# A change to a kernel

A Trainium2 kernel in raw Bass. Each change is traced through the code before it is run; then its result is given, and at the end why.

## The inputs

The reference program's inputs, by name, type and shape:

~~~text
x: float32 [32, 128, 128]
cond_1024: float32 [32, 128]
L0_cond_W: float32 [128, 256]
L0_cond_b: float32 [128]
L0_cond_alpha: float32 [128]
L0_attn_Wq: float32 [128, 128]
L0_attn_bq: float32 [128]
L0_attn_Wk: float32 [128, 128]
L0_attn_bk: float32 [128]
L0_attn_Wv: float32 [128, 128]
L0_attn_bv: float32 [128]
L0_attn_Wo: float32 [128, 128]
L0_attn_bo: float32 [128]
L0_attn_rel_k_emb: float32 [257, 8]
L0_attn_rel_v_emb: float32 [257, 8]
L0_cond2_Wx: float32 [128, 128]
L0_cond2_Wh: float32 [128, 128]
L0_cond2_b: float32 [128]
L0_ffn_router_w: float32 [8, 128]
L0_ffn_expert_w1: float32 [8, 512, 128]
L0_ffn_expert_b1: float32 [8, 512]
L0_ffn_expert_w2: float32 [8, 128, 512]
L0_ffn_expert_b2: float32 [8, 128]
~~~

## The kernel

This version passes the check below. Parts that the changes do not touch are left out, as marked.

~~~python
from contextlib import ExitStack
import concourse.bass as bass
from concourse import mybir
F32 = mybir.dt.float32
U32 = mybir.dt.uint32
I32 = mybir.dt.int32
ALU = mybir.AluOpType
ACT = mybir.ActivationFunctionType
AX = mybir.AxisListType
P = 128
B = 32
T = 128
D = 128
H = 16
DH = D // H
QUAD = 4
NHG = H // QUAD
BANK = 512
E = 8
FF = 512
FC = FF // P
TC = BANK // B
NCH = T // TC
JT = BANK // P
GB = 4
NG = B // GB
N = B * T
NT = N // P
CAP = N + P
NS = 71
NULL = NS - 2 * N // P
# ... lines 32 to 34 left out
def build(nc, a):
    with ExitStack() as ctx:
        def sb(name, shape, dt=F32):
            return ctx.enter_context(nc.sbuf_tensor(name, shape, dt))
        def sem(name):
            return ctx.enter_context(nc.semaphore(name))
        s2_dram = nc.dram_tensor("s2_scratch", (H * B, T, T), F32).ap()
        ident = sb("ident", [P, P])
        q_all = sb("q_all", [P, B, T])
        wz, wh = sb("wz", [P, D]), sb("wh", [P, D])
        wq, wk, wv, wo = (sb(n, [P, D]) for n in ("wq", "wk", "wv", "wo"))
        wx2, wh2 = sb("wx2", [P, D]), sb("wh2", [P, D])
        cols = sb("cols", [P, 6])
# ... lines 48 to 50 left out
        k_all = sb("k_all", [P, B, T])
        wod, wf = sb("wod", [P, D]), sb("wf", [P, D])
        bias2 = sb("bias2", [P, 1])
# ... lines 54 to 56 left out
        TOT = hs[:].rearrange("p t b -> p (t b)").rearrange("p (b h d) -> p b h d", h=H, d=DH)
        att = ctx.enter_context(ExitStack())
        def sba(name, shape, dt=F32):
            return att.enter_context(nc.sbuf_tensor(name, shape, dt))
        kb_home = sb("kb_home", [P, 2, QUAD * QUAD * T])
        KB = [kb_home[:, i].rearrange("p (h b t) -> p h b t", h=QUAD, b=QUAD) for i in range(2)]
        HH = H // 2
        RING = 4
        s2t = [sba(f"s2t{i}", [P, HH, T]) for i in range(RING)]
# ... lines 66 to 68 left out
        def sbs(name, shape, dt=F32):
            return scan.enter_context(nc.sbuf_tensor(name, shape, dt))
# ... lines 71 to 75 left out
        mask = sbs("mask", [P, QUAD])
        RK = sbs("RK", [P, REL])
        QD = [sbs(f"QD{i}", [P, QUAD, QUAD, B]) for i in range(3)]
        SETS = 4
        stage = [sbs(f"s2stage{i}", [P, NHG, QUAD, T]) for i in range(SETS)]
        banks = ctx.enter_context(nc.psum_tensor("banks", [P, 8 * BANK], F32))
        ps = [banks[:, i * BANK:(i + 1) * BANK] for i in range(8)]
# ... lines 83 to 87 left out
        s_late = sem("attention_weights_loaded")
# ... lines 89 to 93 left out
        s_qps = sem("query_sums_ready")
        s_kps = sem("key_sums_ready")
        s_qd = sem("query_blocks_ready")
        s_qf = sem("queries_copied")
        s_kf = sem("keys_copied")
        s_s2 = sem("relative_scores_ready")
        s_s2c = sem("relative_scores_copied")
        s_s2w = [sem(f"relative_scores_written{i}") for i in range(SETS)]
# ... lines 102 to 108 stand in the diff
        s_wf = sem("fused_weights_ready")
        s_wfc = sem("fused_weights_copied")
        s2_out = s2_dram.rearrange("(g n) q k -> n g q k", g=NHG)
        VG = B // 4
        parts = ((0, 1), (1, 3), (3, 4))
# ... lines 114 to 119 stand in the diff
        def relk_window(j, t):
            return RK[32 * j:32 * j + 32, T - 1 - t:2 * T - 1 - t]
        def load_keys(sp, g):
# ... lines 123 to 132 stand in the diff
            mm.then_inc(s_vps, 1)
        def copy_values(dve, g, bank):
            dve.wait_ge(s_vps, g + 1)
            dve.tensor_tensor(V9[:, 4 * g:4 * g + 4, :, 0:DH], ps[bank][:].rearrange("p (b h d) -> p b h d", b=4, d=DH),
                              bv_bc[:].rearrange("p (h d) -> p h d", d=DH).unsqueeze(1).broadcast_to([P, 4, H, DH]),
# ... lines 138 to 146 stand in the diff
                sp.dma_start(xT1[:, QUAD:TC, :], a["xT"][:, QUAD:TC, :]).then_inc(s_x[0], 16)
                sp.dma_start(xz[0][:, QUAD:], a["xz"][:, QUAD:TC]).then_inc(s_xz[0], 16)
                sp.dma_start(RK[:], a["rk"]).then_inc(s_att_in, 16)
                for dst, src in ((mask[:], a["mask"]), (wq[:], a["wq"]), (wk[:], a["wk"])):
                    sp.dma_start(dst, src).then_inc(s_att_in, 16)
                sp.dma_start(xT1[:, TC:, :], a["xT"][:, TC:, :]).then_inc(s_x[1], 16)
                sp.dma_start(xz[1][:], a["xz"][:, TC:2 * TC]).then_inc(s_xz[1], 16)
                win = bass.AP(a["relv"].tensor, 0, [[DH, P], [1, T * DH]])
                sp.dma_start(relv[:].rearrange("p q d -> p (q d)"), win).then_inc(s_late, 16)
# ... lines 156 to 179 stand in the diff
                        at = slice(32 * c, 32 * c + 32)
                        mm = pe.matmul(ps[bank][at, lo:hi], w[:, at], moving, start=first, stop=last,
                                       tile_position=(0, 32 * c), skip_group_check=True)
                    return mm
                def project(w, bank, G):
# ... lines 185 to 189 left out
                def query_sums(G):
                    if G == 0:
                        pe.wait_ge(s_att_in, 16 * 4)
                    else:
                        pe.wait_ge(s_qf, G)
                    project(wq, 2, G).then_inc(s_qps, 1)
                def key_sums(G):
                    if G:
                        pe.wait_ge(s_kf, G)
                    project(wk, 3, G).then_inc(s_kps, 1)
                def scores(t):
# ... lines 201 to 210 stand in the diff
                                       QD[G % 3][32 * j:32 * j + 32, tl].rearrange("p h b -> p (h b)"),
                                       relk_window(j, t), start=True, stop=True, tile_position=(32 * j, 0))
                    if tl == QUAD - 1:
                        mm.then_inc(s_s2, 1)
                input_sums(0)
                for t in range(T):
# ... lines 217 to 223 left out
                    if k == 0 and SG + 1 < NQ:
                        input_sums(SG + 1)
                    if G >= 0 and k in (1, 2):
                        scores(QUAD * G + 2 * k - 2)
# ... lines 228 to 253 stand in the diff
                act.preload_act_table_set("sigmoid_and_others")
                act.wait_ge(s_scan_in, 16 * SCAN_IN)
                act.wait_ge(s_leak, 1)
                act.activation(gl[:, :, 1], h0[:], ACT.Copy, scale=leak[:, 0:1])
                def copy_keys(G):
                    act.wait_ge(s_kps, G + 1)
                    act.activation(k_all[:, :, quad(G)].rearrange("p b t -> p t b"),
                                   ps[3][:, 0:QUAD * B].rearrange("p (t b) -> p t b", b=B), ACT.Identity,
                                   bias=cols[:, 3:4]).then_inc(s_kf, 1)
                for t in range(T):
                    SG, k = t // QUAD, t % QUAD
                    act.wait_ge(s_gpre, t + 1)
                    act.activation(gl[:, :, 0], ps[SG % 2][:, k * B:(k + 1) * B], ACT.Sigmoid, bias=cols[:, 0:1])\
                       .then_inc(s_gate, 1)
                    act.wait_ge(s_pre, t + 1)
                    act.activation(hs[:, t, :], pre[:, :, 1], ACT.Tanh).then_inc(s_h, 1)
                    if t + 1 < T:
                        act.wait_ge(s_h, t + 1)
# ... lines 272 to 294 stand in the diff
                    sums = ps[2][:, 0:QUAD * B].rearrange("p (t b) -> p t b", b=B)
                    dve.wait_ge(s_qps, G + 1)
                    dve.tensor_scalar(q_all[:, :, quad(G)].rearrange("p b t -> p t b"), sums, cols[:, 2:3], None,
                                      ALU.add).then_inc(s_qf, 1)
                def copy_scores(G, x):
                    if x == 0:
                        dve.wait_ge(s_s2, G + 1)
                        if G >= SETS:
                            dve.wait_ge(s_s2w[G % SETS], 16 * (G // SETS))
                    lo, hi = parts[x]
                    dve.tensor_copy(stage[G % SETS][:, lo:hi].rearrange("p g q k -> p (g q k)"),
                                    banks[:, (4 + lo) * BANK:(4 + hi) * BANK]).then_inc(s_s2c, 1)
                for t in range(T):
# ... lines 308 to 320 left out
                    if k == 0 and G >= 1:
                        copy_scores(G - 1, 2)
# ... lines 323 to 349 stand in the diff
                pool.wait_ge(s_att_in, 16 * 4)
                def block_queries(G):
# ... lines 352 to 358 stand in the diff
                        op = pool.tensor_scalar(QD[G % 3][:, :, h, :], q_all[:, :, quad(G)].rearrange("p b t -> p t b"),
                                                mask[:, h:h + 1], None, ALU.mult)
# ... lines 361 to 366 stand in the diff
                at = slice(32 * c, 32 * c + 32)
                mm = pe.matmul(ps[bank][at, lo:hi], w[:, at], moving, start=first, stop=last,
                               tile_position=(0, 32 * c), skip_group_check=True)
            return mm
        def inputs_of_scan2(pe, m, w, columns, lo, n, first):
# ... lines 372 to 381 left out
        with ExitStack() as st4:
            def sb4(name, shape, dt=F32):
                return st4.enter_context(nc.sbuf_tensor(name, shape, dt))
            UG = 2 * GB
            NU = NG * UG
# ... lines 387 to 391 left out
            JOB_AT = (1, 2, 3, 4)
            PIECE_AT = (5, 6, 8, 9)
# ... lines 394 to 399 stand in the diff
            PT = [sb4(f"PT{i}", [P, GBH // 2, T // 2 + 1, 2, 2]) for i in range(2)]
            sc = [sb4(f"sc{i}", [P, HH, T]) for i in range(RING)]
            mx = [sb4(f"mx{i}", [P, HH]) for i in range(RING)]
            w1e = sb4("w1e", [P, BANK])
# ... lines 404 to 411 left out
            s_add = sem("scores_summed_and_maxima_ready")
            s_sub = sem("maxima_subtracted")
            s_tr = sem("scores_transposed")
            s_exp = sem("numerators_ready")
            s_zero = sem("product_bank_cleared")
            s_w1 = sem("value_products_ready")
            s_w2 = sem("relative_value_products_ready")
            s_e6 = sem("product_bank_copied")
# ... lines 420 to 441 left out
            def pieces_before(S):
                return sum(UG * (g + 1) + x < S for g in range(NG - 1)
                           for x in (PIECE_AT if g < NG - 2 else LAST_PIECE_AT))
# ... lines 445 to 453 stand in the diff
                            load_keys(sp, U // UG + 1)
# ... lines 455 to 461 stand in the diff
                    sp.wait_ge(s_xb, 16 * len(XT_AT))
# ... lines 463 to 468 stand in the diff
                                           mx[U % RING][:].unsqueeze(2).broadcast_to([P, HH, T]), ALU.subtract)\
                            .then_inc(s_sub, 1)
                    def add_value(b):
                        if b == 0:
                            pool.wait_ge(s_tot, 2)
                        pool.wait_ge(s_wn, b + 1)
                        pool.wait_ge(s_acc2, pieces_before(2 * b + 4))
                        pool.tensor_tensor(TOT[:, b], TOT[:, b], wn[b % 2][:], ALU.add).then_inc(s_acc1, 1)
                    def add_relative(p, values, n=None, held=None):
                        n = p if n is None else n
                        held = w2q[p % 2] if held is None else held
                        to = TOT[:, n % 2 * H:(n % 2 + 1) * H, n // 2, :]
                        turned = held[:, :, 0:DH]
                        pool.wait_ge(s_w2t, p + 1)
                        pool.wait_ge(s_rec, n + 1)
                        pool.tensor_tensor(turned, turned, rec[:, n * H:(n + 1) * H].unsqueeze(2)
                                           .broadcast_to([P, H, DH]), ALU.mult).then_inc(s_w2n, 1)
                        pool.wait_ge(s_w2n, p + 1)
                        pool.wait_ge(s_acc1, values)
                        pool.tensor_tensor(to, to, turned, ALU.add).then_inc(s_acc2, 1)
                    def clear(i):
                        at = slice(i * B // 2, (i + 1) * B // 2)
                        pool.memset(TOT[:, at], 0.0).then_inc(s_tot, 1)
                    for U in range(LEAD):
                        shift(U)
# ... lines 494 to 503 stand in the diff
                            add_relative(n, min((S - 4) // 2 + 1, B))
                    for i in range(GB - 1):
# ... lines 506 to 515 stand in the diff
                            mm = pe.matmul(ps[j][:], q_all[32 * j:32 * j + 32, b, :],
                                           KB[g % 2][32 * j:32 * j + 32, :, b % GB, :], start=True, stop=True,
                                           tile_position=(32 * j, 0))
                            if j % 2:
# ... lines 520 to 525 stand in the diff
                            blocked = ps[4 + x][:].rearrange("p (a q h x) -> p a h q x", a=2, h=2, x=2)
                            for j in range(4):
                                mm = pe.transpose(blocked[:, j // 2, j % 2], sc[U % RING][:, 4 * x + j, :], ident[:])
                            mm.then_inc(s_tr, 1)
                    def value_product(b):
                        S = 2 * b + 2
                        if b % GB == 0:
                            pe.wait_ge(s_vf, b // GB + 1)
                        if b == 0:
                            pe.wait_ge(s_zero, 1)
# ... lines 536 to 538 left out
                        for h in range(H):
                            i, j = h // QJ, h % QJ
                            bh = b % GB * H + h
                            mm = pe.matmul(ps[6][32 * j:32 * j + DH + 1, i * T:(i + 1) * T], V9[:, b, h, :],
                                           PT[b // GB % 2][:, bh // 2, 0:T // 2, bh % 2, :], start=True, stop=True,
                                           tile_position=(0, 32 * j))
                        mm.then_inc(s_w1, 1)
                    def relative_product(g, k, bank):
                        for ql in range(k * QPJ, (k + 1) * QPJ):
                            for j in range(QJ):
                                q = QL * j + ql
                                mm = pe.matmul(ps[bank][32 * j:32 * j + DH, ql % QPJ * GBH:(ql % QPJ + 1) * GBH],
                                               relv[:, T - 1 - q, :], PT[g % 2][:, :, q // 2, :, q % 2],
                                               start=True, stop=True, tile_position=(0, 32 * j))
                        mm.then_inc(s_w2, 1)
                    def turn_values(b):
                        pe.wait_ge(s_e6, w1_copied(b))
                        if b == 0:
                            pe.wait_ge(s_vf, VG)
                        else:
                            pe.wait_ge(s_wn, b)
                            pe.wait_ge(s_e7, relative_jobs(2 * b + 3, 0))
# ... lines 561 to 568 stand in the diff
                        if (S + LEAD) % 2 == 0 and S + LEAD < NU:
# ... lines 570 to 578 stand in the diff
                            value_product((S - 2) // 2)
                        if 1 <= g < NG and s in JOB_AT:
                            if s % 2:
# ... lines 582 to 585 left out
                    pe.wait_ge(s_add, NU)
# ... lines 587 to 590 left out
                    pe.wait_ge(s_exp, 2 * NU)
# ... lines 592 to 597 left out
                    for c in range(NG):
# ... lines 599 to 606 left out
                        for j in range(GB):
                            mm = pe.transpose(turned[:, j], TOT[:, GB * c + j].rearrange("p h d -> p (h d)"), ident[:])
                        mm.then_inc(s_tt, 1)
                    pe.wait_ge(s_otd, NG // 2)
                    pe.wait_ge(s_ot, NG // 2)
# ... lines 612 to 622 stand in the diff
                            op = dve.tensor_tensor_reduce(out=sc[r][:, h, :],
                                                          in0=ps[2 * (U % 2) + h // 4][:, h % 4 * T:(h % 4 + 1) * T],
                                                          in1=s2t[r][:, h, :], scale=1.0, scalar=LOWEST, op0=ALU.add,
                                                          op1=ALU.max, accum_out=mx[r][:, h:h + 1])
                        op.then_inc(s_add, 1)
                    def normalise_values(b):
                        turned = ps[7][:].rearrange("p (h r) -> p h r", r=32)
                        at = rec[:, b * H:(b + 1) * H].unsqueeze(2)
                        dve.wait_ge(s_w1t, b + 1)
                        dve.reciprocal(at, turned[:, :, DH:DH + 1]).then_inc(s_rec, 1)
# ... lines 633 to 637 left out
                    def turn_relative(n):
                        if n >= 2:
                            dve.wait_ge(s_acc2, n - 1)
                        dve.transpose(w2q[n % 2][:].rearrange("p h r -> p (h r)"),
                                      w2e[:, n % GB * H:(n % GB + 1) * H, :].rearrange("p h q -> p (h q)"))\
                            .then_inc(s_w2t, 1)
# ... lines 644 to 650 stand in the diff
                            normalise_values((S - 4) // 2)
                        if S + LEAD < NU:
# ... lines 653 to 660 stand in the diff
                    dve.wait_ge(s_w2, JOBS * NG)
                    products = banks[:, 0:JOBS * BANK].rearrange("p (q n) -> p n q", n=GBH)
                    for i in range(GB):
                        if i < 2:
                            dve.wait_ge(s_acc2, B - GB - 1 + i)
                        n = LAST[i]
                        dve.transpose(last_turned[i][:], products[:, n % GB * H:(n % GB + 1) * H, :]).then_inc(s_w2t, 1)
# ... lines 668 to 674 left out
                    to = TOT[:, n % 2 * H:(n % 2 + 1) * H, n // 2, :]
                    dve.tensor_tensor(to, to, held, ALU.add).then_inc(s_accd, 1)
                    for c in range(1, NG, 2):
                        dve.wait_ge(s_tt, c + 1)
                        dve.tensor_copy(OT[:, :, GB * c:GB * (c + 1)], ps[TOT_BANKS[c]][:].rearrange("p (t b) -> p t b", b=GB))\
# ... lines 680 to 687 stand in the diff
                        for x in range(2):
                            act.wait_ge(s_tr, 2 * U + x + 1)
                            act.activation(pairs[:, 2 * (2 * u + x):2 * (2 * u + x) + 2],
                                           ps[4 + x][:].rearrange("p (a r) -> p a r", a=2), ACT.Exp,
                                           scale=DH ** -0.5).then_inc(s_exp, 1)
                    def copy_relative(g, k, bank, done):
                        act.wait_ge(s_w2, JOBS * g + k + 1)
                        if k == 0 and g >= 1:
                            act.wait_ge(s_w2t, GB * g)
                        act.activation(w2e[:, :, k * QPJ:(k + 1) * QPJ],
                                       ps[bank][:].rearrange("p (q n) -> p n q", n=GBH), ACT.Copy).then_inc(done, 1)
                    for S in range(NU + 1):
                        g, s = S // UG, S % UG
                        if S < NU:
                            numerators(S)
                        if S >= 2 and S % 2 == 0:
                            b = (S - 2) // 2
                            act.wait_ge(s_w1, b + 1)
                            if b:
                                act.wait_ge(s_w1t, b)
                            act.activation(w1e[:], ps[6][:], ACT.Copy).then_inc(s_e6, 1)
                        if 1 <= g < NG and s in JOB_AT:
                            copy_relative(g - 1, JOB_AT.index(s), 6 if s % 2 else 7, s_e6 if s % 2 else s_e7)
                    for c in range(0, NG, 2):
                        act.wait_ge(s_tt, c + 1)
                        act.activation(OT[:, :, GB * c:GB * (c + 1)], ps[TOT_BANKS[c]][:].rearrange("p (t b) -> p t b", b=GB),
                                       ACT.Copy).then_inc(s_ot, 1)
# ... lines 715 to 717 left out
        yg_dram = nc.dram_tensor("expert_outputs", (2 * N + (E + NULL) * P, D), F32).ap()
# ... lines 719 to 785 left out
        RX = 8
# ... lines 787 to 801 left out
        yr = [sb(f"yr{i}", [P, D + 1]) for i in range(RX)]
# ... lines 803 to 807 left out
        s_ys = [sem(f"tile_outputs_scattered{i}") for i in range(RX)]
# ... lines 809 to 814 left out
        s_yr = sem("tile_outputs_ready")
        s_w2r = sem("second_weights_ready")
        s_tpass = sem("gpsimd_tile_wait_passed")
# ... lines 818 to 853 left out
        with nc.Block() as block:
# ... lines 855 to 1030 left out
            def _(act):
# ... lines 1032 to 1048 left out
                def gelu(k, s):
                    act.wait_ge(s_up, s + 3)
                    act.wait_ge(s_dn, s + 1)
                    for f in range(FC):
                        op = act.activation(hid[k % 2][:, f, :], ps[2 + k % 2][:, f * P:(f + 1) * P], ACT.Gelu,
                                            bias=w1b[k % 2][:, FF + f:FF + f + 1])
# ... lines 1055 to 1074 left out
                for k in range(RX):
                    act.wait_ge(s_ys[k], 16 * (NS // RX + (k < NS % RX)))
                act.wait_ge(s_sum, NCH - RY)
                for i in range(2):
                    half = slice(i * JT // 2, (i + 1) * JT // 2)
                    act.dma_start(yb[(NCH - 1) % RY][:, 1, half], yin[NCH - 1, 1][:, half]).then_inc(s_last[i], 16)
            @block.gpsimd
            def _(pool):
                pool.wait_ge(s_rin, 16)
                pool.memset(ones[:], 1.0)
                pool.memset(pad[:, :, 0:D], 0.0)
                pool.tensor_copy(pad[:, :, D].bitcast(U32), padid[:]).then_inc(s_pad, 1)
                def step(m, scan_on, route_on):
                    if not route_on:
                        return
                    if not scan_on:
                        return
                    c = m - 1
                    pool.wait_ge(s_slot, c + 2)
                    for k in range(2 * JT):
                        if scatter_step(c, k) < T:
                            pool.wait_ge(s_h2, scatter_step(c, k) + 1)
                            scatter(c, k)
                def scatter(c, k):
                    o = c % 2
                    pool.indirect_dma_start(xg_dram, bass.IndirectOffsetOnAxis(slotu[o][:, k:k + 1], 0),
# ... lines 1101 to 1116 stand in the diff
                dve.sem_inc(s_slot, 1)
                dve.wait_ge(s_rin, 16)
                dve.wait_ge(s_pad, 1)
                for i, at in enumerate((E, SEG)):
# ... lines 1121 to 1123 left out
                def add_rows(m):
                    at = x1r[:, m * JT:(m + 1) * JT, :]
                    dve.tensor_tensor(at, at, bo_bc[:].unsqueeze(1).broadcast_to([P, JT, D]), ALU.add).then_inc(s_bo, 1)
                    dve.wait_ge(s_y, m + 1)
                    dve.wait_ge(s_bo, m + 1)
                    dve.tensor_tensor(at, ps[6 - m % 2][:].rearrange("p (j d) -> p j d", d=D), at, ALU.add).then_inc(s_x1r, 1)
# ... lines 1130 to 1138 left out
                def tile_values(i):
                    tlink(dve.tensor_reduce(value[:], jumps[i][:], AX.X, ALU.add))
                    dve.tensor_tensor(spread[:], ident[:].unsqueeze(1).broadcast_to([P, 2, P]),
                                      value[:].unsqueeze(2).broadcast_to([P, 2, P]), ALU.mult).then_inc(s_val, 1)
# ... lines 1143 to 1383 left out
        "mask": np.tile(np.eye(QUAD, dtype=np.float32), (P // QUAD, 1)),
# ... lines 1385 to 1409 left out
~~~

## The check

Each version is built for the chip and then run in the instruction-level simulator with its race detector on. The run must end, and the outputs must be finite and agree with the reference within bounds. A version can fail by a data race, a semaphore race, a deadlock, NaN or inf, wrong values, a read of memory that it has not written, or a refusal by the build. The simulator fills memory that was never written with NaN and refuses most reads of bytes that still belong to an earlier tile.

## Change 1, to the kernel above

~~~diff
--- before.py
+++ after.py
@@ -102,7 +102,13 @@
         s_kz = sem("key_blocks_cleared")
         s_kb = [sem(f"key_blocks_loaded{i}") for i in range(2)]
         s_s2l = [sem(f"relative_scores_loaded{i}") for i in range(RING)]
-        s_s2e = sem("last_relative_scores_copied")
+        s_tail = sem("last_relative_scores_ready")
+        s_first = sem("last_first_quads_copied")
+        s_second = sem("last_second_quad_copied")
+        s_others = sem("last_other_quads_copied")
+        s_head = sem("last_first_quads_written")
+        s_rest = sem("last_other_quads_written")
+        s_kb0 = sem("first_key_blocks_ready")
         s_vps = sem("value_sums_ready")
         s_vf = sem("values_copied")
         s_qe = sem("last_query_blocks_ready")
@@ -114,6 +120,8 @@
         PARTS = len(parts)
         NQ = T // QUAD
         LATE = 9
+        EARLY = 2
+        QE = T - QUAD * SETS
         SCAN_IN = 5
         def state(t):
             return hs[:, t, :] if t >= 0 else h0[:]
@@ -123,10 +131,10 @@
             for h in range(QUAD):
                 sp.dma_start(KB[g % 2][h::QUAD, h], k_all[h::QUAD, 4 * g:4 * g + 4, :]).then_inc(s_kb[g % 2], 16)
         s2_in = s2_dram.rearrange("(h p r) q k -> q h p r k", h=H, r=2)
-        def load_relative(sp, U):
+        def load_relative(sp, U, lo=0, hi=T):
             b, half = U // 2, U % 2
-            src = s2_in[:, b % H:b % H + 1, half * HH:(half + 1) * HH, b // H:b // H + 1, :]
-            sp.dma_start(s2t[U % RING][:], src.rearrange("q a p r k -> q (a p r) k")).then_inc(s_s2l[U % RING], 16)
+            src = s2_in[lo:hi, b % H:b % H + 1, half * HH:(half + 1) * HH, b // H:b // H + 1, :]
+            sp.dma_start(s2t[U % RING][lo:hi], src.rearrange("q a p r k -> q (a p r) k")).then_inc(s_s2l[U % RING], 16)
         def values(pe, g, bank):
             for j in range(4):
                 mm = pe.matmul(ps[bank][:, j * D:(j + 1) * D], hs[:, :, 4 * g + j], wv[:], start=True, stop=True)
@@ -138,9 +146,8 @@
                               ALU.add).then_inc(s_vf, 1)
         def quad(G):
             return slice(QUAD * G, QUAD * G + QUAD)
-        with nc.Block() as block:
-            @block.sync
-            def _(sp):
+        if True:
+            def scan_sync(sp):
                 sp.dma_start(xT1[:, 0:QUAD, :], a["xT"][:, 0:QUAD, :]).then_inc(s_scan_in, 16)
                 for dst, src in ((wh[:], a["wh"]), (cols[:], a["cols"])):
                     sp.dma_start(dst, src).then_inc(s_scan_in, 16)
@@ -156,24 +163,46 @@
                 for dst, src in ((wv[:], a["wv"]), (wo[:], a["wo"]), (wx2[:], a["wx2"]), (wh2[:], a["wh2"]),
                                  (wod[:], a["wod"]), (hc[:], a["condT"]), (ident[:], a["ident"]), (bv_bc[:], a["bv"].partition_broadcast(P))):
                     sp.dma_start(dst, src).then_inc(s_late, 16)
-                for G in range(NQ):
+                for G in range(NQ - 3):
                     m = (G + 1) // QUAD
                     if (G + 1) % QUAD == 0 and 1 <= m < NCH - 1:
                         sp.wait_ge(s_pre, m * TC)
                         sp.dma_start(xz[(m + 1) % 2][:], a["xz"][:, (m + 1) * TC:(m + 2) * TC])\
                           .then_inc(s_xz[(m + 1) % 2], 16)
-                    if G < NQ - 2:
-                        sp.wait_ge(s_s2c, PARTS * (G + 1))
-                    else:
-                        sp.wait_ge(s_s2e, 2 * (G - NQ + 3))
+                    sp.wait_ge(s_s2c, PARTS * (G + 1))
                     sp.dma_start(s2_out[:, :, quad(G), :], stage[G % SETS][:]).then_inc(s_s2w[G % SETS], 16)
+                def write_head(G):
+                    sp.dma_start(s2_out[:, 0:1, quad(G), :], stage[G % SETS][:, 0:1]).then_inc(s_head, 16)
+                def write_rest(G):
+                    sp.dma_start(s2_out[:, 1:, quad(G), :], stage[G % SETS][:, 1:]).then_inc(s_rest, 16)
                 for s in range(SETS):
-                    sp.wait_ge(s_s2w[s], 16 * (NQ // SETS))
-                for U in range(RING // 2):
+                    sp.wait_ge(s_s2w[s], 16 * (NQ // SETS - 1))
+                load_relative(sp, 0, 0, QE)
+                sp.wait_ge(s_s2c, PARTS * (NQ - 3) + 1)
+                write_head(NQ - 3)
+                load_relative(sp, 1, 0, QE)
+                sp.wait_ge(s_first, 1)
+                write_head(NQ - 2)
+                sp.wait_ge(s_first, 2)
+                write_head(NQ - 1)
+                sp.wait_ge(s_s2w[0], 16 * (NQ // SETS))
+                sp.wait_ge(s_head, 16 * (SETS - 1))
+                for U in range(EARLY):
+                    load_relative(sp, U, QE, T)
+                for U in range(EARLY, RING):
                     load_relative(sp, U)
+                sp.wait_ge(s_s2c, PARTS * (NQ - 2))
+                write_rest(NQ - 3)
+                sp.wait_ge(s_second, 1)
+                sp.wait_ge(s_others, 2)
+                write_rest(NQ - 2)
+                sp.wait_ge(s_others, 5)
+                write_rest(NQ - 1)
+                sp.wait_ge(s_kf, NQ)
+                sp.wait_ge(s_kz, 2)
+                load_keys(sp, 1)
                 sp.wait_ge(s_late, 16 * LATE)
-            @block.tensor
-            def _(pe):
+            def scan_tensor(pe):
                 pe.wait_ge(s_scan_in, 16 * SCAN_IN)
                 def column_products(bank, lo, hi, w, moving, first, last):
                     for c in range(QUAD):
@@ -201,10 +230,7 @@
                     G, tl = t // QUAD, t % QUAD
                     if tl == 0:
                         pe.wait_ge(s_qd, G + 1)
-                        if G == NQ - 1:
-                            pe.wait_ge(s_qe, 1)
-                            pe.wait_ge(s_s2e, 2)
-                        elif G:
+                        if G:
                             pe.wait_ge(s_s2c, PARTS * G)
                     for j in range(QUAD):
                         mm = pe.matmul(ps[4 + j][:, tl * T:(tl + 1) * T],
@@ -228,26 +254,26 @@
                         scores(QUAD * G + 2 * k - 1)
                     if k == 3 and SG >= 1:
                         key_sums(SG - 1)
+                def scores_of(G, quads, at):
+                    for tl in range(QUAD):
+                        for j in quads:
+                            mm = pe.matmul(ps[at + j][:, tl * T:(tl + 1) * T],
+                                           QD[G % 3][32 * j:32 * j + 32, tl].rearrange("p h b -> p (h b)"),
+                                           relk_window(j, QUAD * G + tl), start=True, stop=True, tile_position=(32 * j, 0))
+                    mm.then_inc(s_tail, 1)
                 pe.wait_ge(s_h, T)
                 query_sums(NQ - 1)
-                for G in (NQ - 2, NQ - 1):
-                    for tl in range(QUAD):
-                        scores(QUAD * G + tl)
-                    if G == NQ - 2:
-                        key_sums(NQ - 1)
-                pe.wait_ge(s_late, 16 * LATE)
-                for g in range(VG // 2):
-                    values(pe, g, g % 2)
-                    if g == 1:
-                        pe.wait_ge(s_vf, 1)
-                    if g == 2:
-                        pe.wait_ge(s_vf, 2)
-                    if g == 0:
-                        pe.wait_ge(s_qf, NQ)
-                        pe.matmul(ps[2][:, 0:D], wod[:], wx2[:], start=True, stop=True)
-                        pe.matmul(ps[2][:, D:D + 1], wx2[:], cols[:, 4:5], start=True, stop=True).then_inc(s_wf, 1)
-            @block.scalar
-            def _(act):
+                key_sums(NQ - 1)
+                pe.wait_ge(s_qd, NQ - 1)
+                pe.wait_ge(s_s2c, PARTS * (NQ - 3) + 1)
+                scores_of(NQ - 2, (0,), 4)
+                pe.wait_ge(s_qd, NQ)
+                pe.wait_ge(s_qe, 2)
+                scores_of(NQ - 1, (0,), 0)
+                pe.wait_ge(s_s2c, PARTS * (NQ - 2))
+                scores_of(NQ - 2, (1, 2, 3), 4)
+                return scores_of
+            def scan_scalar(act):
                 act.dma_start(wz[:], a["wz"]).then_inc(s_scan_in, 16)
                 act.dma_start(h0[:], a["condT"]).then_inc(s_scan_in, 16)
                 act.dma_start(xz[0][:, 0:QUAD], a["xz"][:, 0:QUAD]).then_inc(s_xz0, 16)
@@ -272,23 +298,31 @@
                         act.activation(gl[:, :, 1], hs[:, t, :], ACT.Copy, scale=leak[:, 0:1])
                     if k == 0 and SG >= 2:
                         copy_keys(SG - 2)
-                def copy_last(G):
-                    act.wait_ge(s_s2, G + 1)
+                def copy_last(G, quads, ready):
+                    act.wait_ge(s_tail, ready)
                     act.wait_ge(s_s2w[G % SETS], 16 * (G // SETS))
-                    for j in (2, 3):
-                        op = act.activation(stage[G % SETS][:, j].rearrange("p q k -> p (q k)"), ps[4 + j][:], ACT.Copy)
-                    op.then_inc(s_s2e, 1)
+                    for j in quads:
+                        act.activation(stage[G % SETS][:, j].rearrange("p q k -> p (q k)"), ps[4 + j][:], ACT.Copy)\
+                           .then_inc(s_others, 1)
                 copy_keys(NQ - 2)
-                copy_last(NQ - 2)
+                act.wait_ge(s_qps, NQ)
+                queries = q_all[:, :, quad(NQ - 1)].rearrange("p b t -> p t b")
+                act.activation(queries, ps[2][:, 0:QUAD * B].rearrange("p (t b) -> p t b", b=B), ACT.Identity,
+                               bias=cols[:, 2:3]).then_inc(s_qf, 1)
+                act.wait_ge(s_qf, NQ)
+                act.wait_ge(s_s2, NQ - 3)
+                for h in (1, 3):
+                    op = act.activation(QD[(NQ - 1) % 3][:, :, h, :], queries, ACT.Copy, scale=mask[:, h:h + 1])
+                op.then_inc(s_qe, 1)
                 copy_keys(NQ - 1)
-                copy_last(NQ - 1)
                 act.wait_ge(s_kf, NQ)
-                act.wait_ge(s_kz, 2)
-                load_keys(act, 0)
+                act.wait_ge(s_kz, 1)
+                for h in (1, 2):
+                    act.activation(KB[0][:, h], k_all[:, 0:QUAD, :], ACT.Copy, scale=mask[:, h:h + 1]).then_inc(s_kb0, 1)
+                copy_last(NQ - 2, (2, 3), 3)
+                copy_last(NQ - 1, (1, 2, 3), 4)
                 act.preload_act_table_set("exp_and_others")
-                load_keys(act, 1)
-            @block.vector
-            def _(dve):
+            def scan_vector(dve):
                 dve.wait_ge(s_scan_in, 16 * SCAN_IN)
                 dve.tensor_scalar(leak[:], cols[:, 1:2], -1.0, 1.0, ALU.mult, ALU.add).then_inc(s_leak, 1)
                 def copy_queries(G):
@@ -323,27 +357,21 @@
                     if k == 0 and SG >= 1:
                         copy_queries(SG - 1)
                 copy_scores(NQ - 3, 2)
-                copy_queries(NQ - 1)
                 dve.wait_ge(s_qf, NQ)
                 dve.wait_ge(s_s2, NQ - 3)
-                for h in (2, 3):
-                    op = dve.tensor_scalar(QD[(NQ - 1) % 3][:, :, h, :],
-                                           q_all[:, :, quad(NQ - 1)].rearrange("p b t -> p t b"),
-                                           mask[:, h:h + 1], None, ALU.mult)
-                op.then_inc(s_qe, 1)
-                for G in (NQ - 2, NQ - 1):
-                    dve.wait_ge(s_s2, G + 1)
+                dve.tensor_scalar(QD[(NQ - 1) % 3][:, :, 0, :], q_all[:, :, quad(NQ - 1)].rearrange("p b t -> p t b"),
+                                  mask[:, 0:1], None, ALU.mult).then_inc(s_qe, 1)
+                def copy_quad(G, j, bank, done, ready):
+                    dve.wait_ge(s_tail, ready)
                     dve.wait_ge(s_s2w[G % SETS], 16 * (G // SETS))
-                    dve.tensor_copy(stage[G % SETS][:, 0:2].rearrange("p g q k -> p (g q k)"),
-                                    banks[:, 4 * BANK:6 * BANK]).then_inc(s_s2e, 1)
+                    dve.tensor_copy(stage[G % SETS][:, j].rearrange("p q k -> p (q k)"), ps[bank][:]).then_inc(done, 1)
+                copy_quad(NQ - 2, 0, 4, s_first, 1)
+                copy_quad(NQ - 1, 0, 0, s_first, 2)
+                dve.wait_ge(s_kf, NQ)
+                dve.tensor_scalar(KB[0][:, 3], k_all[:, 0:QUAD, :], mask[:, 3:4], None, ALU.mult).then_inc(s_kb0, 1)
+                copy_quad(NQ - 2, 1, 5, s_second, 3)
                 dve.wait_ge(s_late, 16 * LATE)
-                for g in range(VG // 2):
-                    copy_values(dve, g, g % 2)
-                dve.wait_ge(s_wf, 1)
-                dve.tensor_copy(wf[:], ps[2][:, 0:D])
-                dve.tensor_tensor(bias2[:], ps[2][:, D:D + 1], cols[:, 5:6], ALU.add).then_inc(s_wfc, 1)
-            @block.gpsimd
-            def _(pool):
+            def scan_gpsimd(pool):
                 pool.memset(V9[:, :, :, DH:], 1.0)
                 for i in range(2):
                     pool.memset(kb_home[:, i], 0.0).then_inc(s_kz, 1)
@@ -352,7 +380,7 @@
                     pool.wait_ge(s_qf, G + 1)
                     if G >= 3:
                         pool.wait_ge(s_s2, G - 2)
-                    for h in range(QUAD if G < NQ - 1 else 2):
+                    for h in range(QUAD) if G < NQ - 1 else (2,):
                         t = QUAD * (G + 1) + 1 + h // 2
                         if h % 2 == 0 and t < T:
                             pool.wait_ge(s_pre, t + 1)
@@ -361,6 +389,9 @@
                     op.then_inc(s_qd, 1)
                 for G in range(NQ):
                     block_queries(G)
+                pool.wait_ge(s_kf, NQ)
+                pool.wait_ge(s_kz, 2)
+                pool.tensor_scalar(KB[0][:, 0], k_all[:, 0:QUAD, :], mask[:, 0:1], None, ALU.mult).then_inc(s_kb0, 1)
         scan.close()
         def column_products(pe, bank, lo, hi, w, moving, first=True, last=True):
             for c in range(QUAD):
@@ -394,6 +425,7 @@
             LAST_PIECE_AT = (5, 6, 7, 7)
             QPJ = QL // JOBS
             GBH = GB * H
+            VALUES_AT = {0: ((2, 7), (3, 6)), 1: ((4, 7), (5, 6)), 2: ((6, 7),), 3: ((7, 7),)}
             XT_AT = (NU - 6, NU - 4)
             LAST = (B - 4, B - 2, B - 3, B - 1)
             TOT_BANKS = (5, 6, 7, 0, 1, 2, 3, 5)
@@ -445,9 +477,11 @@
             with nc.Block() as block:
                 @block.sync
                 def _(sp):
-                    for U in range(RING // 2, NU):
-                        if U >= RING:
-                            sp.wait_ge(s_add, U - RING + 1)
+                    scan_sync(sp)
+                    for U in range(RING, NU):
+                        sp.wait_ge(s_add, U - RING + 1)
+                        if U == UG:
+                            sp.wait_ge(s_rest, 16 * (SETS - 1))
                         load_relative(sp, U)
                         if U % UG == UG // 2 and 0 < U // UG < NG - 1:
                             sp.wait_ge(s_s1, UG * (U // UG))
@@ -455,7 +489,7 @@
                         if U in XT_AT:
                             m = XT_AT.index(U)
                             for i in range(2):
-                                sp.wait_ge(s_kb[i], NG // 2 * 16 * QUAD)
+                                sp.wait_ge(s_kb[i], (NG // 2 - 1 + i) * 16 * QUAD)
                             sp.dma_start(xT[:, m * TC:(m + 1) * TC, :], a["xT"][:, m * TC:(m + 1) * TC, :]).then_inc(s_xb, 16)
                     sp.wait_ge(s_s1, NU)
                     sp.dma_start(packed, a["packed"]).then_inc(s_rin, 16)
@@ -463,6 +497,7 @@
                     sp.wait_ge(s_rin, 16)
                 @block.gpsimd
                 def _(pool):
+                    scan_gpsimd(pool)
                     def shift(U):
                         pool.wait_ge(s_add, U + 1)
                         pool.tensor_tensor(sc[U % RING][:], sc[U % RING][:],
@@ -494,10 +529,10 @@
                     for S in range(NU + 3):
                         if S + LEAD < NU:
                             shift(S + LEAD)
-                        if S == 2:
+                        if S == 4:
                             pool.wait_ge(s_vps, VG)
-                        if S in (2, 3):
-                            clear(S - 2)
+                            for i in range(2):
+                                clear(i)
                         if S >= 4 and S % 2 == 0:
                             add_value((S - 4) // 2)
                         for n in range(pieces_before(S), pieces_before(S + 1)):
@@ -506,10 +541,11 @@
                         add_relative(B - GB + i, B, LAST[i], last_turned[i])
                 @block.tensor
                 def _(pe):
+                    scores_of = scan_tensor(pe)
                     def content_scores(b):
                         g = b // GB
-                        if b % GB == 0:
-                            pe.wait_ge(s_kb[g % 2], (g // 2 + 1) * (16 * QUAD))
+                        if g and b % GB == 0:
+                            pe.wait_ge(s_kb[g % 2], (g // 2 + g % 2) * (16 * QUAD))
                         if b:
                             pe.wait_ge(s_add, 2 * b)
                         for j in range(QUAD):
@@ -520,6 +556,8 @@
                                 mm.then_inc(s_s1, 1)
                     def turn_scores(U):
                         pe.wait_ge(s_sub, U + 1)
+                        if U == 0:
+                            pe.wait_ge(s_vf, 1)
                         for x in range(2):
                             if U:
                                 pe.wait_ge(s_exp, 2 * U - 1 + x)
@@ -561,8 +599,20 @@
                         for i in range(4):
                             mm = pe.transpose(ps[7][:, i * T:(i + 1) * T], w1e[:, i * T:(i + 1) * T], ident[:])
                         mm.then_inc(s_w1t, 1)
+                    pe.wait_ge(s_kb0, 4)
+                    pe.wait_ge(s_first, 2)
+                    pe.wait_ge(s_qf, NQ)
+                    pe.wait_ge(s_kf, NQ)
                     content_scores(0)
-                    values(pe, VG // 2, 7)
+                    pe.wait_ge(s_second, 1)
+                    pe.wait_ge(s_others, 2)
+                    scores_of(NQ - 1, (1, 2, 3), 4)
+                    pe.wait_ge(s_late, 16 * LATE)
+                    values(pe, 0, 4)
+                    pe.wait_ge(s_others, 5)
+                    values(pe, 1, 7)
+                    pe.matmul(ps[6][:, 0:D], wod[:], wx2[:], start=True, stop=True)
+                    pe.matmul(ps[6][:, D:D + 1], wx2[:], cols[:, 4:5], start=True, stop=True).then_inc(s_wf, 1)
                     content_scores(1)
                     for S in range(NU + 1):
                         g, s = S // UG, S % UG
@@ -570,9 +620,11 @@
                             content_scores((S + LEAD) // 2)
                         if S < NU:
                             turn_scores(S)
-                        if S + 1 < VG // 2:
-                            pe.wait_ge(s_vf, VG // 2 + S + 1)
-                            values(pe, VG // 2 + 1 + S, 7)
+                        for g, bank in VALUES_AT.get(S, ()):
+                            pe.wait_ge(s_vf, g - 1 if bank == 6 or g == 4 else g)
+                            if g == 3:
+                                pe.wait_ge(s_wfc, 1)
+                            values(pe, g, bank)
                         if S >= 3 and S % 2:
                             turn_values((S - 3) // 2)
                         if S >= 2 and S % 2 == 0:
@@ -612,11 +664,11 @@
                     inputs_of_scan2(pe, 0, wf, OT, 0, TC, False).then_inc(s_in, 1)
                 @block.vector
                 def _(dve):
-                    dve.memset(ps[6][:], 0.0).then_inc(s_zero, 1)
+                    scan_vector(dve)
                     def scores(U):
                         r = U % RING
                         dve.wait_ge(s_s1, U + 1)
-                        dve.wait_ge(s_s2l[r], (U // RING + 1) * 16)
+                        dve.wait_ge(s_s2l[r], (U // RING + 1 + (r < EARLY)) * 16)
                         if U >= RING:
                             dve.wait_ge(s_tr, (U - RING + 1) * 2)
                         for h in range(HH):
@@ -644,7 +696,12 @@
                     for U in range(LEAD):
                         scores(U)
                         if U == 0:
-                            copy_values(dve, VG // 2, 7)
+                            copy_values(dve, 0, 4)
+                        if U == 1:
+                            copy_values(dve, 1, 7)
+                            dve.wait_ge(s_wf, 1)
+                            dve.tensor_copy(wf[:], ps[6][:, 0:D])
+                            dve.tensor_tensor(bias2[:], ps[6][:, D:D + 1], cols[:, 5:6], ALU.add).then_inc(s_wfc, 1)
                     for S in range(NU + 3):
                         early = 1 <= S // UG < NG and S % UG in JOB_AT
                         if early and S % 2 == 0:
@@ -653,8 +710,10 @@
                             scores(S + LEAD)
                         if not early and S >= 4 and S % 2 == 0:
                             normalise_values((S - 4) // 2)
-                        if S + 1 < VG // 2:
-                            copy_values(dve, VG // 2 + 1 + S, 7)
+                        for g, bank in VALUES_AT.get(S, ()):
+                            copy_values(dve, g, bank)
+                        if S == 1:
+                            dve.memset(ps[6][:], 0.0).then_inc(s_zero, 1)
                         for n in range(pieces_before(S), pieces_before(S + 1)):
                             dve.wait_ge(s_e7, relative_jobs(UG * (n // GB + 1) + UG - 1, 0))
                             turn_relative(n)
@@ -680,8 +739,16 @@
                             .then_inc(s_otd, 1)
                 @block.scalar
                 def _(act):
+                    scan_scalar(act)
                     def numerators(U):
                         g, u = U // UG, U % UG
+                        if U == 0:
+                            act.wait_ge(s_tail, 4)
+                        if U == UG - 1:
+                            act.wait_ge(s_s2w[0], 16 * (NQ // SETS))
+                        if U == UG:
+                            act.wait_ge(s_head, 16 * (SETS - 1))
+                            act.wait_ge(s_rest, 16 * (SETS - 1))
                         pairs = PT[g % 2][:, :, 0:T // 2].rearrange("p a q h x -> p a (q h x)")
                         if u == 0 and g >= 2:
                             act.wait_ge(s_w2, JOBS * (g - 1))
@@ -1101,16 +1168,16 @@
                                             rows[o][:, k, :], None).then_inc(s_sc[o], 16)
                 chunks(step)
                 def step(i, k, s, has_next, has_second):
+                    pool.wait_ge(s_yr, s + 3)
+                    if not isinstance(s, int) or s < NS - RX + 1:
+                        pool.sem_inc(s_tpass, 1)
+                    pool.indirect_dma_start(yg_dram, bass.IndirectOffsetOnAxis(yr[k][:, D:].bitcast(U32), 0),
+                                            yr[k][:, 0:D], None).then_inc(s_ys[k], 16)
                     if isinstance(s, int) and s in scatter_tiles:
                         c, n = scatter_tiles[s]
                         if (c, n) == (NCH - 1, 0):
                             pool.wait_ge(s_slot, NCH + 1)
                         scatter(c, n)
-                    pool.wait_ge(s_yr, s + 3)
-                    if not isinstance(s, int) or s < NS - RX + 1:
-                        pool.sem_inc(s_tpass, 1)
-                    pool.indirect_dma_start(yg_dram, bass.IndirectOffsetOnAxis(yr[k][:, D:].bitcast(U32), 0),
-                                            yr[k][:, 0:D], None).then_inc(s_ys[k], 16)
                 over_tiles(pool, step)
             @block.vector
             def _(dve):
~~~

### Trace

1. Hunks in order.
 - Semaphores: `s_s2e` goes; `s_tail`, `s_first`, `s_second`, `s_others`, `s_head`, `s_rest`, `s_kb0` come.
 - Constants `EARLY=2`, `QE=112`.
 - `load_relative` takes a q range.
 - The first block becomes functions called inside the second.
 - SP: head/rest writes, split loads, `load_keys(sp,1)`.
 - PE: `scores_of`, tail order.
 - ACT: last queries, QD h=1,3, KB[0] h=1,2, tail copies.
 - DVE: QD h=0, KB[0] h=3, `copy_quad`.
 - Pool: QD h=2, KB[0] h=0.
 - `VALUES_AT`: value sums over banks 6 and 7.
 - Second block: waits for `s_kb`, `s_s2l`, clears, `ps[6]` memset, PT guards.
 - Last: Pool tile step reordered.

2. Tail scores. `s_tail` counts: G=30 quad 0 in bank 4 gives 1; G=31 quad 0 in bank 0 gives 2; G=30 quads 1-3 in banks 5-7 gives 3; G=31 quads 1-3 gives 4. Bank 4 is written after `s_s2c` >= 88, which is part 0 of G=29, quad 0. Banks 5-7 wait for 90, all parts. Bank 0 was last read by the sigmoid of SG=30, and PE waited `s_h` >= 128. Before G=31 quads 1-3, PE waits `s_second` 1 (bank 5) and `s_others` 2 (banks 6, 7). Each overwrite has its copy behind it.

3. QD slot 31%3=1 was last read by G=28; the writers DVE (h=0), ACT (1, 3) and Pool (2) each wait for 29 on `s_s2`. PE waits `s_qd` 32 and `s_qe` 2, so all four heads are there. ACT writes the last queries and raises `s_qf` to 32; could this overtake DVE's 31? No: `query_sums(31)` waits `s_qf` 31 before `s_qps` reaches 32.

4. KB[0]. `mask[p,h]` is 1 where p%4==h, so the masked copy equals the former diagonal load, with zeros elsewhere. ACT waits `s_kz` 1 and Pool 2, but DVE waits only `s_kf` before writing h=3. Does the Pool memset race with it? DVE has passed `s_tail` 2, PE had passed `s_qd` 32 for that, and those Pool instructions follow the memsets. A later Pool instruction completes only when all eight cores finish it, and each core takes its share in order (Trainium skill, GPSIMD Engine Reference). The chain orders the write. `s_kb0` collects 2+1+1=4, as awaited.

5. `content_scores(0)` writes banks 0-3. Bank 0: `s_first` 2. Bank 1: the gates ended before `s_h` 128. Bank 2: `s_qf` 32. Bank 3: `s_kf` 32. Operands `q_all` and KB[0] are covered by `s_qf` 32 and `s_kb0` 4.

6. DRAM scores. The first partial loads take rows 0..111, i.e. G=0..27. SP waits 112 on each `s_s2w`. Stage 0 has an eighth write (G=28) possibly in flight; can its increments stand in for the seventh? DVE waits 112 before it copies G=28, and SP issues that write only after the copy, so no. The remainder of U=0,1 and U=2,3 wait `s_s2w[0]` 128 and `s_head` 48, hence G=28..31 for quad 0. For b=0..3 the rows are 32b+2p, below 128, all quad 0, so U=0..7 need only heads. U=8 uses rows 128 up and first waits `s_rest` 48. Closed.

7. Rest writes: G=29 after `s_s2c` 90; G=30 after `s_second` 1 and `s_others` 2; G=31 after `s_others` 5. All three sources are complete.

8. `s_s2l`: U=0 awaits 32 from two DMAs, U=4 awaits 48, and its load is issued after `s_add` 1, which follows the wait for 32. U=2 awaits 16. Key loads: g=1 on `s_kb[1]` needs 64; g=2 on `s_kb[0]` needs (1+0)*64; at XT time totals are 192 and 256, matching `(NG // 2 - 1 + i)`.

9. Scan buffers share bytes with second-stage tensors while still in use. RK and QD end at `s_tail` 4, awaited by `numerators(0)`. Stage 0 and all heads are complete before `s_s2l` lets `scores(0)` run. PT has 32\*65\*4\*4=33280 bytes each. PT[1] starts at U=8 after `s_head` and `s_rest`. Could PT[0] touch stage 1, or `sc` touch stage 3? Each stage is 8192 bytes. If stage 0 begins inside the last slice of PT[0], as the U=7 wait implies, stage 1 lies beyond 33280 and stage 3 ends below 66560, before `sc`. The exact base is in omitted lines.

10. Values. g=0 in bank 4: copied by `s_first`. g=1 in bank 7 and wf in bank 6: `s_others` 5. `turn_scores(0)` writes bank 4 after `s_vf` 1 and bank 5 after `s_others` 5. S=0: g=2 bank 7 waits `s_vf` 2; g=3 bank 6 waits 2 and `s_wfc` 1. S=1: g=4 waits 3, and bank 7's previous g=2 is exactly 3; g=5 waits 4. S=2: g=6 waits 6. S=3: g=7 waits 7. DVE clears bank 6 at S=1 after copying g=5; `value_product(0)` waits `s_zero`. `turn_values(0)` waits `s_vf` 8. Pool clears TOT, which is hs, at S=4 after `s_vps` 8, before `add_value(0)`.

11. Cycles. ACT's `copy_last(31)` needs PE after `content_scores(0)`, which needs KB parts that ACT, DVE and Pool write earlier in their order. DVE's `scores(0)` needs the head loads, which of the tail copies need only `s_first` 2. PE's `content_scores(1)` needs `s_add` 2; DVE's `copy_values(0)` between needs `s_vps` 1, issued earlier on PE. `s_late` gets 1+8=9 DMAs. PE's S=2 clear comes from DVE's S=1, whose scores need only PE work of S=1 or earlier and the load of U=4. No cycle appears.

12. Last hunk: Pool now waits `s_yr` s+3 before `scatter(c,n)`. If the output of that tile depended on that scatter, this would hang. The producers of `s_yr` and the definition of `scatter_tiles` are left out, so it stays a residual risk. The yr increments, `s_tpass` and `s_ys` keep their mutual order.

13. Weighing: no printed line yields a certain fault. The riskiest new accesses are the PT writes over stage bytes, closed by the wait on `s_s2w[0]` at U=7 and the waits on `s_rest` and `s_head` at U=8. What remains is the hidden layout, the use of tensors after `scan.close()`, and the reordered scatter. The forecast is a pass, with a race or a hang as alternatives.

Verdict before the run: it passes the check (chance of passing: 70 in 100).

### Result

The version failed with a data race.

~~~text
RaceCondition: Single-core race (core 0)
READ(PT0) without proper synchronization with prior op WRITE(PT0) which is Activation instruction #432, but this READ is only synchronized with Activation instructions through #431.
Prior Instruction I-7940 : ACT Activation wait:S[scores_transposed]>=3 out=[dt.float32@PT0_set+1040:[[8320, 128], [260, 2], [1, 256]]] in=[dt.float32@banks_set+2048:[[4096, 128], [1, 512]], 0, 0.3535533905932738, 0] func=ActivationFunctionType.Exp  update:S[numerators_ready]++1
Current Instruction I-2749 :  PE Matmult wait:S[product_bank_copied]>=0 out=[dt.float32@banks_set+3072:[[4096, 8], [1, 64]]] in=[dt.float32@PT0_set:[[8320, 128], [260, 32], [2, 2]], dt.float32@relv_set+1016:[[1024, 128], [1, 8]]] start_tensor_calc=True stop_tensor_calc=True tile_size=(128, 32) tile_position=(0, 0) 
~~~

## Trying a fix

The READ is a PE matmul into bank 6 (`banks_set+3072`), eight partitions by 64 columns, with `relv_set+1016` (q = 0): the first matmul of `relative_product`. The WRITE waits for `scores_transposed` 3 and lands at `PT0_set+1040`, so it is the exp of U=1, x=0. A relative job belongs at S=9 or later. The added PE loop `for g, bank in VALUES_AT.get(S, ())` rebinds `g`, which `g, s = S // UG, S % UG` had set to 0. At S=1 it leaves `g` at 5; `1 <= g < NG and s in JOB_AT` then holds and starts job g-1 = 4 on PT[0]. `turn_scores(1)` has awaited only two exps. S=2 and S=3 slip likewise, with 6 and 7. The loop needs its own name; added waits would keep wrong jobs. DVE's loop tests `S // UG`, so its `g` is harmless.

~~~diff
--- before.py
+++ after.py
@@ -621,9 +621,9 @@
                         if S < NU:
                             turn_scores(S)
-                        for g, bank in VALUES_AT.get(S, ()):
-                            pe.wait_ge(s_vf, g - 1 if bank == 6 or g == 4 else g)
-                            if g == 3:
+                        for v, bank in VALUES_AT.get(S, ()):
+                            pe.wait_ge(s_vf, v - 1 if bank == 6 or v == 4 else v)
+                            if v == 3:
                                 pe.wait_ge(s_wfc, 1)
-                            values(pe, g, bank)
+                            values(pe, v, bank)
                         if S >= 3 and S % 2:
                             turn_values((S - 3) // 2)
~~~

With `v` as the loop name, `g` stays `S // UG` through the step, so PE starts no relative job before S=9 and its job count again matches ACT's `copy_relative`. The value sums keep their groups, banks and waits, and no semaphore or buffer changes. The first fault stopped the run early, so the hidden layout around PT and the stages and the reordered scatter may still show a second fault. A pass is more likely than not. Chance of passing: 77 in 100.

The patched version failed with a data race.

~~~text
RaceCondition: Single-core race (core 0)
WRITE(banks) without proper synchronization with prior op READ(banks) which is DVE instruction #343, but this WRITE is only synchronized with DVE instructions through #325.
Prior Instruction I-6061 : DVE TensorTensor wait:S[value_sums_ready]>=6 out=[dt.float32@V9_set+2880:[[4608, 128], [9, 64], [1, 8]]] in=[dt.float32@banks_set+3072:[[4096, 128], [1, 512]], dt.float32@bv_bc_set:[[128, 128], [0, 4], [1, 128]]] op=AluOpType.add  update:S[values_copied]++1
Current Instruction I-6062 : DVE Memset out=[dt.float32@banks_set+3072:[[4096, 128], [1, 512]]] mode=Const constant=0  update:S[product_bank_cleared]++1
~~~

### A second try, on top of the first

The first fault is gone; one that it hid now shows. I-6061 waits for `value_sums_ready` 6 and reads bank 6 at `banks_set+3072`: it is DVE's `copy_values` of group 5. I-6062 is the memset of `ps[6]` that the change moved from the head of the block to S=1, directly behind that copy. It has no wait, and DVE is synchronized with its own instructions only through #325, while the copy is #343. Issue order on DVE does not order the write behind the read. The copies of groups 0 to 5 raise `s_vf` (`values_copied`) to 6, so the memset must await 6. DVE is the only one that needs this: PE's `value_product(0)` already waits for `s_zero`, and PE's sums of later groups wait on `s_vf` themselves.

~~~diff
--- before.py
+++ after.py
@@ -714,4 +714,5 @@
                             copy_values(dve, g, bank)
                         if S == 1:
+                            dve.wait_ge(s_vf, 6)
                             dve.memset(ps[6][:], 0.0).then_inc(s_zero, 1)
                         for n in range(pieces_before(S), pieces_before(S + 1)):
~~~

The wait counts increments of six copies that DVE issues before it, so it can neither hang nor pass early; group 6 is copied only at S=2. It also covers the earlier copy of group 3 from bank 6, and the `wf` and `bias2` reads lie behind `s_wfc`, which PE awaited before group 3. What remains is later code not yet reached: buffers over the stages, the clear of TOT at S=4 and the reordered scatter. A pass is likely. Chance of passing: 77 in 100.

The patched version passed the check.

The pass confirms the rename and the wait together, though the patched version was not run on a chip. The wait cures the second fault, and the change stays whole. In try 1, "job g-1 = 4" should read group 4, job 0, and the call that takes it is left out. The reordered Pool scatter passed only as part of the whole.

## Why change 1 failed

Python's inner `for` rebinds a name of the enclosing body, and later tests read the value left behind. Before the change the PE value sums in that loop used only `S`, so `g` kept the batch group.

The second rule is that in this check a DVE clear of bytes that an earlier DVE compute instruction reads must be ordered behind that read, for instance by a wait, an explicit drain or the end of a block between them; the order of the code is not enough. Before the change the clear of `ps[6]` opened DVE's part of the second block, with the end of the first block between it and all earlier reads of the bank, and no value sum used bank 6 ahead of it. `VALUES_AT` put groups 3 and 5 there, and the clear moved behind their copies without a wait on `s_vf`.

A chip would be harmed by the first fault: by the code, the stray products likely enter bank 6 behind `values(pe, 5, 6)` without waiting for DVE's copy, and stray `s_w2` increments let later waits pass early. The extent is not run. Whether the second fault would harm a chip is not shown; the evidence for it is the check's message.

The trace in hindsight. Step 10 went through `VALUES_AT` trip by trip, "S=1: g=4 waits 3 ... g=5 waits 4", and treated `g` as local to that loop. It never asked what `g` held afterwards. Its bank and `s_vf` numbers are right, but `if 1 <= g < NG and s in JOB_AT:`, printed further down the same body, was not run with the new value. S=0 escapes because s=0 is not in `JOB_AT`, and S=4 because `VALUES_AT` has no entry.

The same step wrote "DVE clears bank 6 at S=1 after copying g=5" and took the order of the code for a wait. The patched version needed one there.

Step 9 examined PT only against shared stage bytes, so the early PE reader of PT0 was missed. Step 13's "no printed line yields a certain fault" is therefore false, and the PT writes it named as riskiest were not the failing pair.

To carry over. When a change adds an inner Python loop to the body of a schedule loop, compare its loop names with those the outer body reads further down, and evaluate the later conditions with the value left behind at the first trips. When it moves a clear behind a copy on the same engine, look for a wait, an explicit drain or the end of a block that orders the clear behind the copy.
